# A change to a kernel

A Trainium2 kernel in raw Bass for eight cores. Each change is traced through the code before it is run; then its result is given, and at the end why.

## The inputs

From the reference program:

~~~python
kernel_name = 'mk_macaron_d1_jaxref_1024_1448ea'
def setup_inputs(seed: int = 0):
    np.random.seed(seed)
    _w = jnp.asarray
    def _L0_attn_setup():
        import jax, jax.numpy as jnp
        import numpy as np
        DIM = 1024
        DIM_HEAD = 128
        HEADS = 8
        DIM_INNER = DIM_HEAD * HEADS
        key = jax.random.key(seed)
        k_x, k_qkv, k_out = jax.random.split(key, 3)
        x = jax.random.normal(k_x, (2, 2048, DIM), dtype=jnp.float32)
        gamma = jnp.ones((DIM,), dtype=jnp.float32)
        w_qkv = jax.random.uniform(k_qkv, (DIM_INNER * 3, DIM), dtype=jnp.float32, minval=-1.0, maxval=1.0) / np.sqrt(DIM)
        w_out = jax.random.uniform(k_out, (DIM, DIM_INNER), dtype=jnp.float32, minval=-1.0, maxval=1.0) / np.sqrt(DIM_INNER)
        return {'x': x, 'gamma': gamma, 'w_qkv': w_qkv, 'w_out': w_out}
    _L0_attn_in = _L0_attn_setup()
    def _L0_ffn_setup():
        import jax, jax.numpy as jnp
        import numpy as np
        LORA_DIM = 16
        LORA_TOKEN_INDEX = 1
        B, S, D, H = (4, 2048, 1024, 4096)
        key = jax.random.key(seed)
        ks = jax.random.split(key, 6)
        x = jax.random.normal(ks[0], (B, S, D), dtype=jnp.float32)
        W1 = jax.random.normal(ks[1], (H, D), dtype=jnp.float32) * 0.02
        b1 = jnp.zeros((H,), dtype=jnp.float32)
        W2 = jax.random.normal(ks[2], (D, H), dtype=jnp.float32) * 0.02
        b2 = jnp.zeros((D,), dtype=jnp.float32)
        scale = jnp.asarray(0.001, dtype=jnp.float32)
        return {'x': x, 'W1': W1, 'b1': b1, 'W2': W2, 'b2': b2, 'scale': scale}
    _L0_ffn_in = _L0_ffn_setup()
    _d = {
        "L0_attn_x": _L0_attn_in["x"],
        "L0_attn_gamma": _L0_attn_in["gamma"],
        "L0_attn_w_qkv": _L0_attn_in["w_qkv"],
        "L0_attn_w_out": _L0_attn_in["w_out"],
        "L0_ffn_W1": _L0_ffn_in["W1"],
        "L0_ffn_b1": _L0_ffn_in["b1"],
        "L0_ffn_W2": _L0_ffn_in["W2"],
        "L0_ffn_b2": _L0_ffn_in["b2"],
        "L0_ffn_scale": _L0_ffn_in["scale"],
    }
    _x0 = _d["L0_attn_x"]
    _d["L0_attn_x"] = jax.random.normal(jax.random.fold_in(jax.random.key(seed), 1), (16, 2048, 1024), dtype=_x0.dtype)
    del _x0
    return _d
~~~

## The kernel

This version passes the check below. Parts that the changes do not touch are left out, as marked.

~~~python
import contextlib
import numpy as np
import ml_dtypes
import concourse.bass as bass
import concourse.mybir as mybir
F32 = mybir.dt.float32
BF16 = mybir.dt.bfloat16
AF = mybir.ActivationFunctionType
ALU = mybir.AluOpType
AX = mybir.AxisListType
bfnp = ml_dtypes.bfloat16
DM = 1024
S = 2048
BPC = 2
H = 4096
CC = 8
HC = 32
DH = 128
HEADS = 8
NHALF = 2
HPH = 4
SCALE_ATTN = DH ** -0.5
CUSH = 30.0
NT = 1024
LN_EPS = 1e-5
QO0, K0, V0 = 0, 5 * S, 8 * S
NSLAB = 24
SLABW = 4096
SM_B1, SM_GAM, SM_B2, SM_SCALE, SM_W = 0, HC, HC + CC, HC + 2 * CC, HC + 2 * CC + 1
def host_constants():
    c = {}
    c["ident_bf"] = np.eye(128, dtype=bfnp)
    c["mean_bf"] = np.full((128, 128), 1.0 / DM, bfnp)
    c["ones_bf"] = np.ones((128, 128), bfnp)
    c["part_bf"] = np.full((128, 128), 1.0 / 32, bfnp)
    c["mean_f32"] = np.full((128, 128), 1.0 / DM, np.float32)
    j = np.arange(128)[None, :]
    k = np.arange(128)[:, None]
    c["tri_bf"] = np.where(j >= k, 0.0, -1e30).astype(bfnp)
    cols = np.zeros((128, 6), np.float32)
    cols[:, 0] = LN_EPS
    cols[:, 1] = 1e-30
    for i in range(4):
        cols[32 * i, 2 + i] = 1.0
    c["cols_f32"] = cols
    return c
class Sig:
    def __init__(self, sem, step, known):
        self.sem, self.step, self.known = sem, step, known
        self.seen, self.n = {}, 0
    def up(self, key):
        self.n += self.step
        self.seen[key] = self.n
        return self.step
    def at(self, key):
        return self.known[key] if self.known is not None else 1
COMPUTE_SIGS = (
    "sum_mm", "sq_mm", "tr_mm", "even_mm", "h_mm", "m_mm", "proj_mm", "nrm_mm", "s_mm", "rs_mm", "pv_mm", "op_mm",
    "sq", "musq", "lnv", "rstd", "lt_ev", "odd", "gelu", "ev", "proj_ev", "nsq", "bnd_mm", "nmask", "nln", "nsqrt", "exp", "b2h",
    "add", "var", "sub", "xnd", "nmax", "nprod", "nneg", "recip", "hi", "lo", "comb", "take", "oaev", "resa", "wbt", "zero",
    "tsum", "ssum", "rad", "rap", "addp", "xnp",
)
DMA_SIGS = ("ini", "late", "xs0", "xs1", "xs2", "fl0", "fl1", "wc0", "wc1", "wc2", "last") + tuple(
    f"xl{i}" for i in range(8)) + tuple(f"st{i}" for i in range(8)) + tuple(
    f"sp{i}" for i in range(4)) + tuple(f"rl{i}" for i in range(3))
def fresh(st, seq, ti):
    return ti == 0 and not (st == "f1" and seq > 0)
def quads(st, seq, ti, p):
    if ti == 1 and p == 0:
        return [(n, nh) for nh in range(2) for n in range(3)] + [(3, 0), (3, 1)]
    if fresh(st, seq, ti) and p == 0:
        first = [(0, 0), (1, 0), (0, 1), (1, 1)]
    else:
        first = [(0, 0), (0, 1), (1, 0), (1, 1)]
    return first + [(n, nh) for n in range(2, 4) for nh in range(2)]
def next_norms(st, seq, ti):
    if ti == 0:
        return (st, seq, NT), (st, seq, NT + 512)
    if st == "f1":
        return ("at", seq, 0), ("at", seq, 512)
    if seq + 1 < BPC:
        return ("f1", seq + 1, 0), ("f1", seq + 1, 512)
    return None
AT_SLABS = [(hh, n) for hh in range(NHALF) for n in (2, 0, 1)] + [(0, 3), (1, 3)]
FEED = [(seq, st, idx) for seq in range(BPC) for st in ("f1", "f2") for idx in range(16)]
RAW_POS = (0, 1, 2, 0, 1, 0, 2, 1)
SUM_POS = {4: 2, 5: 1, 6: 0, 7: 2}
SUMS = ("S2", "S1", "S3", "S4")
PRODUCTS = ((0, "raw", 0, 0), (1, "raw", 1, 1), (0, "sum", 0, 4), (2, "sum", 1, 3),
            (0, "sum", 2, 5), (2, "sum", 3, 2), (0, "raw", 3, 6))
OUT_OF = ((0, 0), (0, 0), (0, 1), (1, 1), (1, 1), (0, 1), (1, 0))
FINAL_POS = {(0, 0): 1, (0, 1): 5, (1, 0): 6, (1, 1): 4}
NE = 6
def slot_of(st, seq, pos):
    return (pos - seq - (st == "f2")) % 3
def dram_slab(idx):
    p, n = divmod(idx, 8)
    return 2 * n + p if n < 4 else 8 + 4 * p + n - 4
def ev_no(f, ti, p, j, pos):
    return EV_NO[f, ti, p, j, pos]
EVICTED = ((0, 2, 3, 4), (0, 2, 3, 4, 6))
ON_DVE = ((1, 5, 6), (1, 5))
BIASED = (0, 2, 4, 6)
EV_KEYS = [((st, seq), ti, p, j, pos) for seq in range(BPC) for st in ("f1", "f2") for ti in range(2)
           for p in range(2) for j in range(4) for pos in EVICTED[p]]
EV_NO = {key: n for n, key in enumerate(EV_KEYS)}
AHEAD = 3
UNITS = [(h, qb) for h in range(HEADS) for qb in range(4)]
FIRST = [("v", 0, t) for t in range(8)]
# ... lines 110 to 112 left out
LATER = []
# ... lines 114 to 116 left out
HALVES = [(6, 4, 5, 5)] * 5 + [(6, 3, 4, 3), (6, 3, 3, 0), (0, 0, 6, 10)]
OPS = sum(HALVES[-1]) // 2
NORM_AFTER = (3.5, 6, 7, 7, 7, 4.5, 5, 3.5)
BOUND_AFTER = ((5.5, 7, 8.5), (10, 12, 13.5), (10.5, 12.5, 14), (10.5, 12.5, 14), (10.5, 12.5, 14), (7.5, 8.5, 9.5), (8, 9.5, 10.5),
               (6, 7.5, 8.5))
class Order:
    def __init__(self):
        self.items, self.now, self.due, self.open = [], 0.0, [], False
    def settle(self):
        later = []
        for t, item in sorted(self.due, key=lambda d: d[0]):
            held = self.open and item[0] in ("norm", "bound")
            held |= item[0] in ("bound", "root", "shift") and any(
                i[0] in ("norm", "bound", "root") and i[-1] == item[-1] for _, i in later)
            if t <= self.now and not held:
                self.items.append(item)
            else:
                later.append((t, item))
        self.due = later
    def hurry(self, ui):
        self.items += [item for t, item in self.due if item[0] in ("comb", "tail") and item[3] == ui]
        self.due = [d for d in self.due if not (d[1][0] in ("comb", "tail") and d[1][3] == ui)]
    def add(self, item, time):
        self.items.append(item)
        self.now += time
        self.settle()
    def after(self, time, item):
        self.due.append((self.now + time, item))
    def half(self, kind, h, nb, half):
        self.open = half == 0
        self.add(("op" if kind == "op" else "proj", kind, h, nb, half), 1.0)
        if half == 1 and kind in "qk":
            if h >= 2:
                self.after((6.0, 4.5, 3.0, 1.5)[nb], ("sq", kind, h, nb))
            elif nb == 3:
                for i in range(4):
                    self.after(1.5, ("sq", kind, h, i))
# ... lines 154 to 158 left out
def attn_order():
    o = Order()
    for group in FIRST:
        for half in range(2):
# ... lines 163 to 166 left out
    for ui, (h, qb) in enumerate(UNITS):
# ... lines 168 to 172 left out
        for kt in range(nkt):
            while todo and len(scored) <= AHEAD:
                u, k = todo.pop(0)
                o.add(("s",) + UNITS[u] + (k, g, u), 0.2)
                scored.append((u, k, g))
                g += 1
            u, k, gi = scored.pop(0)
            assert (u, k) == (ui, kt)
            o.add(("pv", h, qb, kt, gi, ui), 0.25)
            if kt == 1:
                o.hurry(ui - 1)
            if kt % 8 == 7 or kt == nkt - 1:
                o.add(("sum", h, qb, kt // 8, gi, ui), 0.25 * (kt % 8 + 1) / 4)
            while put < (HALVES[h][qb] * (kt + 1) + nkt - 1) // nkt:
                o.half(*(ops if h == HEADS - 1 else later).pop(0))
# ... lines 188 to 200 left out
AT_SQ_ACT = {g: ((1024, 1536)[g // 4], 2 * (g % 4)) for g in range(8)}
AT_SQ_PE = {g + 2: v for g, v in AT_SQ_ACT.items()}
AT_MEAN = {5: 1024, 9: 1536}
AT_MUSQ = {5: 1024, 9: 1536}
AT_RSTD = {6: 1024, 13: 1536}
SCHED = attn_order()
S_BANK = (0, 1, 2)
SUM_OF = {i[4]: (i[5], i[3] // 8) for i in SCHED if i[0] == "pv"}
RING = 12
LAST_G = {i[5]: i[4] for i in SCHED if i[0] == "pv"}
LAST_PROJ = [i[1:4] for i in SCHED if i[0] == "proj"][-1]
def emit(tables):
    nc = bass.Bass("TRN2", target_bir_lowering=False, dynamic_dma_scratch_size=8192)
    C = host_constants()
    xT = nc.dram_tensor("xT", [BPC, CC, 128, S], F32, kind="ExternalInput").ap()
    outT = nc.dram_tensor("outT", [BPC, CC, 128, S], F32, kind="ExternalOutput").ap()
    wall = nc.dram_tensor("wall", [NSLAB, 128, SLABW], F32, kind="ExternalInput").ap()
    smallh = nc.dram_tensor("smallh", [128, SM_W], F32, kind="ExternalInput").ap()
    kept = nc.dram_tensor("kept", [2 * BPC, 16, 128, SLABW], BF16).ap()
    consts = {k: nc.inline_tensor(v, name=k).ap() for k, v in C.items()}
    with contextlib.ExitStack() as ctx:
        def sb(name, shape, dtype):
            return ctx.enter_context(nc.sbuf_tensor(name, shape, dtype))
        R = sb("R", [128, CC * S], F32)
        arena = sb("arena", [128, HC * NT], BF16)
        xn = sb("xn", [128, CC * S], BF16)
        wb = [sb(f"wb{i}", [128, SLABW], BF16) for i in range(3)]
        tA = sb("tA", [128, 512], F32)
        tB = sb("tB", [128, 512], F32)
        rstd = sb("rstd", [128, 512], F32)
        tC = sb("tC", [128, 512], F32)
        sqt = sb("sqt", [128, 1024], BF16)
        pb = sb("pb", [128, 512 * RING], BF16)
        lt = sb("lt", [128, DM], BF16)
        oddc = [sb(f"oddc{i}", [128, 64], F32) for i in range(2)]
        small = sb("small", [128, SM_W], F32)
        b2half = sb("b2half", [128, CC], F32)
        ident = sb("ident", [128, 128], BF16)
        meanb = sb("meanb", [128, 128], BF16)
        onesb = sb("onesb", [128, 128], BF16)
        meanf = sb("meanf", [128, 128], F32)
        partb = sb("partb", [128, 128], BF16)
        tri = sb("tri", [128, 128], BF16)
        cols = sb("cols", [128, 6], F32)
        nrm = sb("nrm", [128, 2], F32)
        nrd = sb("nrd", [128, 8], F32)
        nrx = sb("nrx", [128, 4], F32)
        negm = sb("negm", [128, HEADS], F32)
        b1c = small[:, SM_B1:SM_B1 + HC]
        gamc = small[:, SM_GAM:SM_GAM + CC]
        scol = small[:, SM_SCALE:SM_SCALE + 1]
        F = [xn[:, 8192 + 4096 * i: 12288 + 4096 * i].bitcast(F32) for i in range(2)]
        nsq = [t[:, 256 * i: 256 * (i + 1)].bitcast(BF16) for t in (tC, rstd) for i in range(2)]
        hi, lo = sqt[:, 0:512], sqt[:, 512:1024]
        evt = [pb[:, 1024 * i: 1024 * (i + 1)].bitcast(F32) for i in range(4)]
        evt += [arena[:, 30720 + 1024 * i: 30720 + 1024 * (i + 1)].bitcast(F32) for i in range(2)]
        ps = [ctx.enter_context(nc.psum_tensor(f"ps{i}", [128, 512], F32)) for i in range(8)]
        p6b = ps[6][:, :].bitcast(BF16)
        g = {}
        for name in COMPUTE_SIGS:
            g[name] = Sig(ctx.enter_context(nc.semaphore(name=name)), 1, tables.get(name))
        for name in DMA_SIGS:
            g[name] = Sig(ctx.enter_context(nc.semaphore(name=name)), 16, tables.get(name))
        def rsl(cc, t0, w=512):
            return R[:, cc * S + t0: cc * S + t0 + w]
        def xsl(st, cc, n0, w=512):
            slot = (n0 // 512) if st == "at" else (n0 // 512) % 2
            c0 = slot * 4096 + cc * 512 + n0 % 512
            return xn[:, c0:c0 + w]
        def act_block(b, x, w=512):
            return arena[:, b * 4096 + x * 512: b * 4096 + x * 512 + w]
        def act_12(s, a, w=512):
            c0 = 28672 + ((s % 2) * 2 + a) * 512
            return arena[:, c0:c0 + w]
        def quarter(slot, u):
            return wb[slot][:, u * 1024:(u + 1) * 1024]
        def added(e, seq, st, oc, n0):
            pos = FINAL_POS[oc % 2, (n0 // 512) % 2]
            name = "rad" if pos in ON_DVE[1] else "rap"
            e.wait_ge(g[name].sem, g[name].at(((st, seq), n0 // NT, 1, oc // 2, pos)))
        def r_ready(e, st, seq, n0, cc):
            if st == "f1" and seq == 0:
                name = ("xs0", "xs1", "xs2", "xs2")[n0 // 512]
                e.wait_ge(g[name].sem, g[name].at(7 if name == "xs2" else 3))
            elif st == "f1":
                for c in range(CC):
                    e.wait_ge(g[f"xl{c}"].sem, g[f"xl{c}"].at((seq, n0 // NT)))
            elif st == "at":
                added(e, seq, "f1", cc, n0)
            else:
                e.wait_ge(g["resa"].sem, g["resa"].at((seq, cc, n0)))
        def on_pool(st, n0):
            return st != "at" and n0 == NT
        def normed(e, st, seq, n0, cc):
            name = "xnp" if on_pool(st, n0) else "xnd"
            e.wait_ge(g[name].sem, g[name].at((st, seq, n0, cc)))
        def qcol(h, nb):
            return (QO0 + h * S if h < 5 else V0 + (h - 5) * S) + nb * 512
        def kcol(h, t0):
            return K0 + (h % 3) * S + t0
        def vcol(hh, kt):
            return V0 + hh * 4 * S + kt * 512
        def ln_places(st, n0):
            if (st, n0) == ("at", 1536):
                return tB, tA, rstd, 6, 4
            if (st, n0) in (("f1", 0), ("f1", NT), ("at", 0), ("f2", 512), ("f2", NT)):
                return tB, tA, rstd, 6, 7
            return tC, tC, tC, 5, 7
        def ln_temps(st, n0):
            if st == "at" and n0 < 1536:
                return F[n0 // NT][:, 0:512], F[n0 // NT][:, 512:1024]
            if st == "at" or st == "f2" and n0 < NT:
                return evt[0], evt[1]
            return tB, tA
        def summed_on_dve(st, seq, n0):
            return (st, seq) == ("f1", 0) and n0 < NT or st == "at" and n0 >= NT
        def odd_at(st, seq):
            return oddc[(2 * seq + (st == "f2")) % 2]
# ... lines 319 to 334 left out
        def at_released(seq, m):
            if m >= 6:
                return "op_mm", (seq, 3, CC - 1)
            hh, n = AT_SLABS[m]
            half = [i[1:4] for i in SCHED if i[0] == "proj" and i[1] == "qkv"[n]
                    and i[2] // (1 if n == 2 else 4) == hh]
            return "proj_mm", (seq,) + half[-1]
        def stored(e, feed, n_over):
            seq, st, idx = feed
            e.wait_ge(g[f"sp{n_over % 4}"].sem, g[f"sp{n_over % 4}"].at((seq, st, n_over)))
        def attn_slab(e, seq, hh, n):
            m = AT_SLABS.index((hh, n))
            slot = slot_of("at", seq, m)
            e.wait_ge(g[f"wc{slot}"].sem, g[f"wc{slot}"].at((seq, m)))
            return wb[slot]
        def tensor_program(pe):
            freed = {}
            def bank_free(b):
                if b in freed:
                    name, key = freed[b]
                    pe.wait_ge(g[name].sem, g[name].at(key))
            def ln_mean(st, seq, n0):
                k = (st, seq, n0)
                src, _, _, b, _ = ln_places(st, n0)
                bank_free(b)
                name = "add" if summed_on_dve(st, seq, n0) else "addp"
                pe.wait_ge(g[name].sem, g[name].at((k, 6)))
                pe.matmul(ps[b][:, :], meanf[:, :], src[:, :], start=True, stop=True).then_inc(
                    g["sum_mm"].sem, g["sum_mm"].up(k))
                freed[b] = ("sub", (k, CC - 1))
            def ln_square(st, seq, n0, cc):
                k = (st, seq, n0)
                b = ln_places(st, n0)[4]
                if cc == 0:
                    bank_free(b)
                pe.wait_ge(g["sq"].sem, g["sq"].at((k, cc)))
                pr = cc % 2
                pe.matmul(ps[b][:, :], meanb[:, :], sqt[:, pr * 512:(pr + 1) * 512], start=(cc == 0),
                          stop=(cc == CC - 1)).then_inc(g["sq_mm"].sem, g["sq_mm"].up((k, cc)))
                freed[b] = ("var", k)
            def turn_tokens(st, seq):
                normed(pe, st, seq, 0, CC - 1)
                bank_free(6)
                for cc in range(CC):
                    i = pe.transpose(p6b[0:16, cc * 128:(cc + 1) * 128], xsl(st, cc, 1, 16), ident[:, :])
                i.then_inc(g["tr_mm"].sem, g["tr_mm"].up((st, seq)))
                freed[6] = ("lt_ev", (st, seq))
            def even_row(feed, half):
                seq, st, idx = feed
                p, n = divmod(idx, 8)
                pe.wait_ge(g["lt_ev"].sem, g["lt_ev"].at((st, seq)))
                bank_free(4)
                if n < 4:
                    row = lt[:, p * 512:(p + 1) * 512]
                else:
                    row = lt[:, half * 512:(half + 1) * 512].rearrange("t (o s) -> t s o", s=4)
                pe.matmul(ps[4][:, :], ident[:, 2 * n:2 * n + 1].broadcast_to([128, 128]), row, start=True,
                          stop=True).then_inc(g["even_mm"].sem, g["even_mm"].up((feed, half)))
                freed[4] = ("wbt", (feed, half if n >= 4 else 1))
            def weights(st, seq, ti, p, n, half):
                if ti == 0:
                    pe.wait_ge(g["wbt"].sem, g["wbt"].at(((seq, st, 8 * p + n), half)))
                elif half == 0:
                    rl = g[f"rl{slot_of(st, seq, RAW_POS[n])}"]
                    pe.wait_ge(rl.sem, rl.at((seq, st, 8 * p + n)))
# ... lines 400 to 470 left out
            def start():
                for cc in range(CC):
                    ln_square("f1", 0, 0, cc)
                ln_mean("f1", 0, 0)
                for cc in range(CC):
                    ln_square("f1", 0, 512, cc)
                turn_tokens("f1", 0)
                even_row((0, "f1", 0), 0)
                ln_mean("f1", 0, 512)
            def attn(seq):
                wo = {}
                def out_projection(qb, oc, b, f0, f1):
# ... lines 483 to 491 left out
                    if f1 == 2 * HPH:
                        m.then_inc(g["op_mm"].sem, g["op_mm"].up((seq, qb, oc)))
                        freed[b] = ("resa", (seq, oc, qb * 512))
                pe.wait_ge(g["late"].sem, g["late"].at("all"))
                turn, scoring, groups = 0, False, 0
                for item in SCHED:
# ... lines 498 to 501 left out
                    if what == "proj":
# ... lines 503 to 523 left out
                        if half == 1:
                            m.then_inc(g["proj_mm"].sem, g["proj_mm"].up((seq, kind, h, nb)))
                            freed[b] = ("proj_ev", (seq, kind, h, nb))
                            turn += 1
                    elif what == "op":
                        _, _, qb, oc, half = item
                        if half == 0:
                            bank_free(b)
                        out_projection(qb, oc, b, 4 * half, 4 * half + 4)
                        turn += half
                    elif what == "norm":
                        _, kind, h = item
                        bank_free(b)
# ... lines 537 to 541 left out
                        turn += 1
                    elif what == "bound":
                        h = item[1]
                        bank_free(b)
# ... lines 546 to 549 left out
                        turn += 1
                    elif what == "s":
                        _, h, qb, kt, gi, ui = item
                        if not scoring:
# ... lines 554 to 580 left out
                            g["pv_mm"].sem, g["pv_mm"].up((seq, gi)))
                        freed[ob] = ("oaev", (seq, ui))
                    elif what == "sum":
                        _, h, qb, batch, gi, ui = item
                        if batch == 0:
                            bank_free(5)
                        last = min(8 * batch + 7, 4 * qb + 3)
                        for kt in range(8 * batch, last + 1):
                            j = kt % 4
                            w0 = 128 * max(0, kt - 4 * qb)
                            p0 = ((gi - last + kt) % RING) * 512
                            if qb == 0:
                                m = pe.matmul(ps[5][:, w0:512], onesb[:, :], pb[:, p0 + w0:p0 + 512], start=(kt == 0),
                                              stop=(kt == 3))
                            else:
                                m = pe.matmul(ps[5][32 * j:32 * j + 32, w0:512], onesb[:, 0:32],
                                              pb[:, p0 + w0:p0 + 512], start=(kt < 4), stop=(kt >= 4 * qb))
                        m.then_inc(g["rs_mm"].sem, g["rs_mm"].up((seq, ui, batch)))
                        freed[5] = ("take", (seq, ui))
                    elif what == "comb":
                        _, h, qb, ui = item
                        pe.wait_ge(g["hi"].sem, g["hi"].at((seq, ui)))
# ... lines 603 to 606 left out
                for qb in range(4):
                    for oc in range(CC):
# ... lines 609 to 625 left out
                        if n == 25:
                            even_row((seq, "f2", 0), 0)
            pe.wait_ge(g["ini"].sem, g["ini"].at("all"))
            for seq in range(BPC):
                if seq == 0:
# ... lines 631 to 634 left out
        def scalar_program(act):
            held = {}
            def free(name):
                for s, k in held.get(name, ()):
                    act.wait_ge(g[s].sem, g[s].at(k))
            def ln_square(st, seq, n0, cc):
                k = (st, seq, n0)
                r_ready(act, st, seq, n0, cc)
                pr = cc % 2
                free(f"sqt{pr}")
                act.activation(sqt[:, pr * 512:(pr + 1) * 512], rsl(cc, n0), AF.Square).then_inc(
                    g["sq"].sem, g["sq"].up((k, cc)))
                held[f"sqt{pr}"] = [("sq_mm", (k, cc))]
            def ln_musq(st, seq, n0):
                k = (st, seq, n0)
                _, mus, _, b, _ = ln_places(st, n0)
                if mus is tA:
                    free("tA")
                act.wait_ge(g["sum_mm"].sem, g["sum_mm"].at(k))
                act.activation(mus[:, :], ps[b][:, :], AF.Square).then_inc(g["musq"].sem, g["musq"].up(k))
            def ln_rstd(st, seq, n0):
# ... lines 656 to 663 left out
                act.activation(dev[:, :], dev[:, :], AF.Exp, scale=-0.5).then_inc(g["rstd"].sem, g["rstd"].up(k))
                last = [("xnp" if on_pool(st, n0) else "xnd", (st, seq, n0, CC - 1))]
                if (st, n0) != ("at", NT):
                    held["tA"] = last
                    held["rstd"] = last
            def ln_squares(st, seq, n0, cc0=0, cc1=CC):
                for cc in range(cc0, cc1):
                    ln_square(st, seq, n0, cc)
            def tokens(st, seq):
                free("lt")
                act.wait_ge(g["zero"].sem, g["zero"].at(0))
                act.wait_ge(g["tr_mm"].sem, g["tr_mm"].at((st, seq)))
                act.copy(lt[0:16, :], p6b[0:16, :]).then_inc(g["lt_ev"].sem, g["lt_ev"].up((st, seq)))
                free(f"odd{(2 * seq + (st == 'f2')) % 2}")
                odd = xn[:, 0:4096].rearrange("p (c t) -> p c t", c=CC)[:, :, 2:17:2].rearrange("p c i -> p i c")
                act.mul(odd_at(st, seq)[:, :].rearrange("p (i c) -> p i c", c=CC), odd, scol).then_inc(
                    g["odd"].sem, g["odd"].up((st, seq)))
                last = (seq, st, 15)
                held["lt"] = [("even_mm", (last, 1))]
                held[f"odd{(2 * seq + (st == 'f2')) % 2}"] = [("wbt", (last, 1))]
            def front(st, seq):
                ln_squares(st, seq, 0)
                ln_musq(st, seq, 0)
                ln_rstd(st, seq, 0)
                ln_squares(st, seq, 512)
                tokens(st, seq)
                ln_musq(st, seq, 512)
                ln_rstd(st, seq, 512)
# ... lines 692 to 745 left out
            def attn(seq):
                turn, scoring, groups = 0, False, 0
                for item in SCHED:
# ... lines 749 to 755 left out
                    if what == "proj" and item[4] == 1:
# ... lines 757 to 761 left out
                        if kind == "q":
                            if h >= 5 and nb == 0:
                                act.wait_ge(g["pv_mm"].sem, g["pv_mm"].at((seq, LAST_G[15])))
                            i = act.mul(arena[:, qcol(h, nb):qcol(h, nb) + 512], ps[b][:, :], float(SCALE_ATTN))
                        elif kind == "k":
                            if h >= 3 and nb == 0:
                                act.wait_ge(g["pv_mm"].sem, g["pv_mm"].at((seq, LAST_G[4 * (h - 3) + 3])))
                            i = act.copy(arena[:, kcol(h, nb * 512):kcol(h, nb * 512) + 512], ps[b][:, :])
                        else:
# ... lines 771 to 780 left out
                        groups += 1
                    elif what == "root":
                        h = item[1]
                        act.wait_ge(g["nprod"].sem, g["nprod"].at((seq, h, 1)))
# ... lines 785 to 787 left out
                        act.activation(nrx[:, 3:4], nrx[:, 3:4], AF.Exp, scale=0.5).then_inc(
                            g["nsqrt"].sem, g["nsqrt"].up((seq, h)))
                    elif what == "s":
                        _, h, qb, kt, gi, ui = item
                        w0 = 128 * max(0, kt - 4 * qb)
# ... lines 793 to 795 left out
                        if gi >= RING:
                            act.wait_ge(g["rs_mm"].sem, g["rs_mm"].at((seq,) + SUM_OF[gi - RING]))
                        act.wait_ge(g["s_mm"].sem, g["s_mm"].at((seq, gi)))
                        act.activation(pb[:, p0 + w0:p0 + 512], ps[S_BANK[gi % 3]][:, w0:512], AF.Exp,
                                       bias=negm[:, h:h + 1]).then_inc(g["exp"].sem, g["exp"].up((seq, gi)))
                held["rstd"] = [("nrm_mm", (seq, "k", HEADS - 1))]
                held["sqt0"] = held["sqt1"] = [("comb", (seq, 31))]
                front("f2", seq)
            act.wait_ge(g["ini"].sem, g["ini"].at("all"))
            for seq in range(BPC):
                if seq == 0:
# ... lines 807 to 812 left out
        def vector_program(dve):
            held = {}
            def free(name):
                for s, k in held.get(name, ()):
                    dve.wait_ge(g[s].sem, g[s].at(k))
            def ln_add(st, seq, n0, j):
# ... lines 819 to 829 left out
                else:
                    dve.wait_ge(g["add"].sem, g["add"].at((k, j - 1)))
                    i = dve.tensor_add(t[:, :], t[:, :], rsl(j + 1, n0))
                i.then_inc(g["add"].sem, g["add"].up((k, j)))
            def ln_sum(st, seq, n0):
                for j in range(7):
                    ln_add(st, seq, n0, j)
            def ln_var(st, seq, n0):
                k = (st, seq, n0)
                dve.wait_ge(g["musq"].sem, g["musq"].at(k))
                dve.wait_ge(g["sq_mm"].sem, g["sq_mm"].at((k, CC - 1)))
                _, mus, _, _, b = ln_places(st, n0)
                dve.tensor_sub(mus[:, :], ps[b][:, :], mus[:, :]).then_inc(g["var"].sem, g["var"].up(k))
            def ln_one(st, seq, n0, cc):
                k = (st, seq, n0)
                _, _, dev, b, _ = ln_places(st, n0)
                if cc == 0:
                    dve.wait_ge(g["rstd"].sem, g["rstd"].at(k))
                    free("tB")
                    free("xn")
                t = ln_temps(st, n0)[cc % 2]
                if cc >= 2:
                    normed(dve, st, seq, n0, cc - 2)
                dve.tensor_sub(t[:, :], rsl(cc, n0), ps[b][:, :]).then_inc(g["sub"].sem, g["sub"].up((k, cc)))
                held["tB"] = [("xnp" if on_pool(st, n0) else "xnd", (st, seq, n0, CC - 1))]
                if dev is tC:
                    held["tC"] = held["tB"]
                if on_pool(st, n0):
                    return
                dve.wait_ge(g["sub"].sem, g["sub"].at((k, cc)))
                if st == "at":
                    i = dve.scalar_tensor_tensor(xsl(st, cc, n0), t[:, :], gamc[:, cc:cc + 1], dev[:, :], ALU.mult,
                                                 ALU.mult)
                else:
                    i = dve.tensor_mul(xsl(st, cc, n0), t[:, :], dev[:, :])
                i.then_inc(g["xnd"].sem, g["xnd"].up((st, seq, n0, cc)))
            def ln_apply(st, seq, n0):
                for cc in range(CC):
                    ln_one(st, seq, n0, cc)
            def make(feed, half):
                seq, st, idx = feed
                p, n = divmod(idx, 8)
                if half == 0 or n >= 4:
                    dve.wait_ge(g["even_mm"].sem, g["even_mm"].at((feed, half)))
                if half == 0:
                    dve.wait_ge(g["odd"].sem, g["odd"].at((st, seq)))
                    last = released(st, seq, 0, p, n)
                    if last is not None:
                        dve.wait_ge(g[last[0]].sem, g[last[0]].at(last[1]))
                    over = {1: 8 * p - 1, 3: 8 * p, 4: 8 * p + 1, 5: 8 * p + 3}.get(n, -1)
                    if over >= 0:
                        stored(dve, feed, over)
                dve.wait_ge(g[f"fl{half}"].sem, g[f"fl{half}"].at(feed))
                odd = odd_at(st, seq)
                wt = wb[slot_of(st, seq, RAW_POS[n])]
                for k in range(4):
                    cc = 4 * half + k if n < 4 else 4 * p + k
                    c0 = (4 * half + k) * 512
                    i = dve.scalar_tensor_tensor(wt[:, c0:c0 + 512], ps[4][:, :], odd[:, n * 8 + cc: n * 8 + cc + 1],
                                                 F[half][:, k * 512:(k + 1) * 512], ALU.mult, ALU.add)
                i.then_inc(g["wbt"].sem, g["wbt"].up((feed, half)))
            def make_slab(feed):
                make(feed, 0)
                make(feed, 1)
            def weight_sum(f, ti, p, n, what):
                st, seq = f
                raw, sums = slot_of(st, seq, RAW_POS[n]), slot_of(st, seq, SUM_POS[n])
                feed = (seq, st, 8 * p + n)
                u = SUMS.index(what)
                if what == "S1":
                    if ti == 0:
                        dve.wait_ge(g["wbt"].sem, g["wbt"].at((feed, 1)))
                        stored(dve, feed, 8 * p + (2 if n == 4 else n - 1))
                    else:
                        dve.wait_ge(g[f"rl{raw}"].sem, g[f"rl{raw}"].at((seq, st, 8 * p + n)))
                    if n == 4:
                        dve.wait_ge(g["h_mm"].sem, g["h_mm"].at((f, ti, p, 2, 1, 3)))
                if n > 4 and what == "S1":
                    dve.wait_ge(g["ssum"].sem, g["ssum"].at((f, ti, p, n - 1, "S4")))
                if n > 4 and what in ("S1", "S2", "S4"):
                    dve.wait_ge(g["m_mm"].sem, g["m_mm"].at((f, ti, p, n - 5, {"S2": 0, "S1": 1, "S4": 6}[what])))
                x, y, op = {"S1": (quarter(raw, 2), quarter(raw, 3), ALU.add),
                            "S3": (quarter(raw, 0), quarter(raw, 2), ALU.subtract),
                            "S2": (quarter(sums, 1), quarter(raw, 0), ALU.subtract),
                            "S4": (quarter(raw, 1), quarter(sums, 0), ALU.subtract)}[what]
                if what in ("S2", "S4"):
                    dve.wait_ge(g["ssum"].sem, g["ssum"].at((f, ti, p, n, "S1" if what == "S2" else "S2")))
                dve.tensor_tensor(quarter(sums, u), x, y, op).then_inc(g["ssum"].sem, g["ssum"].up((f, ti, p, n, what)))
            def weight_sums(f, ti, p, n):
                for what in ("S1", "S3", "S2"):
                    weight_sum(f, ti, p, n, what)
            def act_sums(f, ti, p, s):
                b11, b21, b22, t1, t2, t3, t4 = (act_block(b, 2 * s, 1024) for b in (0, 1, 2, 3, 4, 5, 6))
                b12 = act_12(s, 0, 1024)
                dve.wait_ge(g["gelu"].sem, g["gelu"].at((f, ti, p, s, 1, 3)))
                dve.tensor_sub(t3, b22, b12).then_inc(g["tsum"].sem, g["tsum"].up((f, ti, p, s, "T3")))
                dve.tensor_sub(t1, b12, b11).then_inc(g["tsum"].sem, g["tsum"].up((f, ti, p, s, "T1")))
                dve.wait_ge(g["tsum"].sem, g["tsum"].at((f, ti, p, s, "T3")))
                dve.tensor_add(t2, t3, b11).then_inc(g["tsum"].sem, g["tsum"].up((f, ti, p, s, "T2")))
                dve.wait_ge(g["tsum"].sem, g["tsum"].at((f, ti, p, s, "T2")))
                dve.tensor_sub(t4, b21, t2).then_inc(g["tsum"].sem, g["tsum"].up((f, ti, p, s, "T4")))
            def residual_add(f, ti, p, j, pos):
                st, seq = f
                oc, nh = 2 * j + OUT_OF[pos][0], OUT_OF[pos][1]
                r = rsl(oc, ti * NT + nh * 512)
                key = (f, ti, p, j, pos)
                if pos in (1, 5):
                    dve.wait_ge(g["rap"].sem, g["rap"].at((f, ti, p, j, {1: 0, 5: 2}[pos])))
                dve.wait_ge(g["m_mm"].sem, g["m_mm"].at(key))
                b = 3 if PRODUCTS[pos][0] == 0 and j % 2 == 1 else PRODUCTS[pos][0]
                dve.scalar_tensor_tensor(r, ps[b][:, :], 0.5, r, ALU.mult, ALU.add).then_inc(
                    g["rad"].sem, g["rad"].up(key))
            def ffn(st, seq):
                f = (st, seq)
                for ti in range(2):
                    norms = next_norms(st, seq, ti)
                    for p in range(2):
# ... lines 947 to 976 left out
                        if a and not new:
                            apply = [[(a, c) for c in range(4)], [(a, c) for c in range(4, 8)],
                                     [(b, c) for c in range(4)], [(b, c) for c in range(4, 8)]]
                        elif a:
                            apply = [[], [(a, c) for c in range(3)], [(a, c) for c in range(3, 6)],
                                     [(a, c) for c in range(6, 8)]]
# ... lines 983 to 1013 left out
            def start():
                ln_sum("f1", 0, 0)
                ln_var("f1", 0, 0)
                ln_apply("f1", 0, 0)
                ln_sum("f1", 0, 512)
                make_slab((0, "f1", 0))
            def attn(seq):
                def residual(qb, oc, b):
                    dve.wait_ge(g["op_mm"].sem, g["op_mm"].at((seq, qb, oc)))
                    dve.tensor_add(rsl(oc, qb * 512), rsl(oc, qb * 512), ps[b][:, :]).then_inc(
                        g["resa"].sem, g["resa"].up((seq, oc, qb * 512)))
# ... lines 1025 to 1035 left out
                for item in SCHED:
# ... lines 1037 to 1042 left out
                    if what == "proj":
                        turn += item[4]
                    elif what == "op" and item[4] == 1:
                        turn += 1
                        residual(item[2], item[3], b)
                    elif what == "sq":
                        _, kind, h, nb = item
                        dve.wait_ge(g["proj_ev"].sem, g["proj_ev"].at((seq, kind, h, nb)))
# ... lines 1051 to 1054 left out
                        dve.tensor_mul(nsq[nb], arena[:, c0:c0 + 512], arena[:, c0:c0 + 512]).then_inc(
                            g["nsq"].sem, g["nsq"].up((seq, kind, h, nb)))
                    elif what == "norm":
                        _, kind, h = item
                        w = "qk".index(kind)
# ... lines 1060 to 1068 left out
                        held["nrd"] = (seq, h)
                    elif what == "bound":
                        h = item[1]
                        turn += 1
# ... lines 1073 to 1076 left out
                        dve.tensor_mul(nrx[:, 2:3], nrx[:, 0:1], nrx[:, 1:2]).then_inc(
                            g["nprod"].sem, g["nprod"].up((seq, h, 1)))
                    elif what == "shift":
                        h = item[1]
                        dve.wait_ge(g["nsqrt"].sem, g["nsqrt"].at((seq, h)))
                        if seq > 0:
                            dve.wait_ge(g["exp"].sem, g["exp"].at((seq - 1, LAST_G[31])))
                        dve.tensor_scalar(negm[:, h:h + 1], nrx[:, 3:4], -1.01, float(CUSH), ALU.mult,
                                          ALU.add).then_inc(g["nneg"].sem, g["nneg"].up((seq, h)))
                    elif what == "split":
                        _, h, qb, ui = item
                        dve.wait_ge(g["rs_mm"].sem, g["rs_mm"].at((seq, ui, qb // 2)))
                        dve.tensor_copy(hi, ps[5][:, :]).then_inc(g["hi"].sem, g["hi"].up((seq, ui)))
                        dve.wait_ge(g["hi"].sem, g["hi"].at((seq, ui)))
                        dve.tensor_sub(lo, ps[5][:, :], hi).then_inc(g["lo"].sem, g["lo"].up((seq, ui)))
                    elif what == "tail":
                        _, h, qb, ui = item
                        rec = tA if ui % 2 == 0 else tB
# ... lines 1095 to 1097 left out
                        if qb == 0:
                            dve.wait_ge(g["rs_mm"].sem, g["rs_mm"].at((seq, ui, 0)))
                        else:
                            dve.wait_ge(g["comb"].sem, g["comb"].at((seq, ui)))
# ... lines 1102 to 1104 left out
                        dve.wait_ge(g["recip"].sem, g["recip"].at((seq, ui)))
                        dve.wait_ge(g["pv_mm"].sem, g["pv_mm"].at((seq, LAST_G[ui])))
                        dve.tensor_mul(arena[:, o0:o0 + 512], ps[3 + ui % 2][:, :], rec[:, :]).then_inc(
                            g["oaev"].sem, g["oaev"].up((seq, ui)))
# ... lines 1109 to 1111 left out
                for qb in range(4):
                    for oc in range(CC):
# ... lines 1114 to 1127 left out
                        if n >= 28:
                            ln_one("f2", seq, 512, n - 28)
            dve.wait_ge(g["ini"].sem, g["ini"].at("all"))
            for seq in range(BPC):
                if seq == 0:
# ... lines 1133 to 1136 left out
        def gpsimd_program(pool):
# ... lines 1138 to 1153 left out
            def ln_scale(st, seq, n0, cc):
                t = ln_temps(st, n0)[cc % 2]
                dev = ln_places(st, n0)[2]
                pool.wait_ge(g["sub"].sem, g["sub"].at(((st, seq, n0), cc)))
                pool.tensor_mul(xsl(st, cc, n0), t[:, :], dev[:, :]).then_inc(
                    g["xnp"].sem, g["xnp"].up((st, seq, n0, cc)))
            def residual_add(f, ti, p, j, pos):
                st, seq = f
                oc, nh = 2 * j + OUT_OF[pos][0], OUT_OF[pos][1]
                r = rsl(oc, ti * NT + nh * 512)
                key = (f, ti, p, j, pos)
                if pos == 4:
                    pool.wait_ge(g["rap"].sem, g["rap"].at((f, ti, p, j, 3)))
                elif p == 1:
                    name, before = {0: ("rad", 1), 2: ("rad", 5), 3: ("rap", 4), 6: ("rad", 6)}[pos]
                    pool.wait_ge(g[name].sem, g[name].at((f, ti, 0, j, before)))
                pool.wait_ge(g["ev"].sem, g["ev"].at(key))
                pool.tensor_add(r, r, evt[ev_no(*key) % NE][:, :]).then_inc(g["rap"].sem, g["rap"].up(key))
            def attn_weights(seq, m):
                slot = slot_of("at", seq, m)
                if m < 3:
                    sig, key = "m_mm", (("f1", seq), 1, 1) + ((2, 5), (3, 6), (3, 5))[m]
                else:
                    sig, key = at_released(seq, m - 3)
                pool.wait_ge(g[sig].sem, g[sig].at(key))
                ld = g[f"wc{slot}"]
                pool.dma_start(wb[slot][:, :], wall[16 + 4 * AT_SLABS[m][0] + AT_SLABS[m][1]],
                               max_dma_last_dim=4096).then_inc(ld.sem, ld.up((seq, m)))
            def store(seq, ti, oc):
                added(pool, seq, "f2", oc, ti * NT)
                added(pool, seq, "f2", oc, ti * NT + 512)
                st = g[f"st{oc}"]
                pool.dma_start(outT[seq][oc][:, ti * NT:(ti + 1) * NT], rsl(oc, ti * NT, NT)).then_inc(
                    st.sem, st.up((seq, ti)))
            def refill(seq, ti, oc):
                st, ld = g[f"st{oc}"], g[f"xl{oc}"]
                pool.wait_ge(st.sem, st.at((seq, ti)))
                pool.dma_start(rsl(oc, ti * NT, NT), xT[seq + 1][oc][:, ti * NT:(ti + 1) * NT]).then_inc(
                    ld.sem, ld.up((seq + 1, ti)))
            def ffn(st, seq):
                f = (st, seq)
                for ti in range(2):
                    norms = next_norms(st, seq, ti)
                    for p in range(2):
# ... lines 1198 to 1204 left out
                        if st == "f1" and seq > 0 and ti == 0 and p == 0:
                            pool.wait_ge(g["wbt"].sem, g["wbt"].at(((seq, "f1", 2), 1)))
                            for oc in range(CC):
                                refill(seq - 1, 1, oc)
# ... lines 1209 to 1241 left out
        def sync_program(sp):
            R3 = R[:, :].rearrange("p (cc s) -> p cc s", cc=CC)
            def x_block(blk):
                for c in range(4):
                    s = g[f"xs{blk}"]
                    sp.dma_start(R3[:, 2 * c:2 * c + 2, blk * 512:(blk + 1) * 512],
                                 xT[0][2 * c:2 * c + 2, :, blk * 512:(blk + 1) * 512].rearrange(
                                     "c p s -> p c s")).then_inc(s.sem, s.up(c))
            x_block(0)
            ini = g["ini"]
            for dst, src in ((meanb, consts["mean_bf"]), (meanf, consts["mean_f32"]), (cols, consts["cols_f32"]),
                             (ident, consts["ident_bf"]), (small, smallh)):
                sp.dma_start(dst[:, :], src).then_inc(ini.sem, ini.up("all"))
            def keep(feed):
                seq, st, idx = feed
                sp.wait_ge(g["wbt"].sem, g["wbt"].at((feed, 1)))
                sg = g[f"sp{idx % 4}"]
                slot = slot_of(st, seq, RAW_POS[idx % 8])
                sp.dma_start(kept[2 * seq + (st == "f2")][idx], wb[slot][:, :]).then_inc(sg.sem, sg.up(feed))
            def again(seq, st, idx):
                p, n = divmod(idx, 8)
                sig, key = released(st, seq, 1, p, n)
                sp.wait_ge(g[sig].sem, g[sig].at(key))
                stored(sp, (seq, st, idx), idx)
                if idx < 3:
                    over = (13, 15, 14)[idx]
                    stored(sp, (seq, st, over), over)
                slot = slot_of(st, seq, RAW_POS[n])
                ld = g[f"rl{slot}"]
                sp.dma_start(wb[slot][:, :], kept[2 * seq + (st == "f2")][idx]).then_inc(ld.sem, ld.up((seq, st, idx)))
            for k, feed in enumerate(FEED):
                seq, st, idx = feed
                if k == 1:
                    x_block(1)
                    late = g["late"]
                    for dst, src in ((onesb, consts["ones_bf"]), (partb, consts["part_bf"]), (tri, consts["tri_bf"])):
                        sp.dma_start(dst[:, :], src).then_inc(late.sem, late.up("all"))
                if 2 <= k < 2 + CC:
                    s = g["xs2"]
                    sp.dma_start(rsl(k - 2, NT, NT), xT[0][k - 2][:, NT:S]).then_inc(s.sem, s.up(k - 2))
                for half in range(2):
                    if k > 0:
                        sp.wait_ge(g["wbt"].sem, g["wbt"].at((FEED[k - 1], half)))
                    if st == "f2" and idx == 0:
                        sp.wait_ge(g["proj_mm"].sem, g["proj_mm"].at((seq,) + LAST_PROJ))
                    ld = g[f"fl{half}"]
                    sp.dma_start(F[half][:, :], wall[dram_slab(idx)][:, half * 2048:(half + 1) * 2048]).then_inc(
                        ld.sem, ld.up(feed))
                if idx > 0:
                    keep(FEED[k - 1])
                if idx == 15:
                    keep(feed)
                    for i in range(16):
                        again(seq, st, i)
            last = g["last"]
            for oc in range(CC):
                for nh in range(2):
                    n0 = NT + nh * 512
                    added(sp, BPC - 1, "f2", oc, n0)
                    sp.dma_start(outT[BPC - 1][oc][:, n0:n0 + 512], rsl(oc, n0)).then_inc(last.sem, last.up((oc, nh)))
            sp.wait_ge(last.sem, last.n)
        with nc.Block() as block:
            block.tensor(tensor_program)
            block.scalar(scalar_program)
            block.vector(vector_program)
            block.gpsimd(gpsimd_program)
            block.sync(sync_program)
        counts = {name: s.seen for name, s in g.items()}
    return nc, counts
def build():
    _, counts = emit({})
    nc, _ = emit(counts)
    return nc
def weight_slabs(w_qkv, w_out, w1, w2):
    f32 = np.float32
    out = np.empty((NSLAB, 128, SLABW), f32)
    out[0:8] = np.asarray(w1, f32).reshape(8, 512, CC, 128).transpose(0, 3, 2, 1).reshape(8, 128, SLABW)
    out[8:16] = np.asarray(w2, f32).reshape(4, 2, 128, 4, 2, 2, 2, 128).transpose(4, 0, 7, 1, 5, 6, 3, 2).reshape(8, 128, SLABW)
    qkv = np.asarray(w_qkv, f32).reshape(3, 2, 512, CC, 128).transpose(1, 0, 4, 3, 2).reshape(2, 3, 128, SLABW)
    wo = np.asarray(w_out, f32).reshape(DM, 2, 4, 128).transpose(1, 3, 2, 0).reshape(2, 128, SLABW)
    for hh in range(NHALF):
        out[16 + hh * 4:19 + hh * 4] = qkv[hh]
        out[19 + hh * 4] = wo[hh]
    return out
def shard_inputs(L0_attn_x, L0_attn_gamma, L0_attn_w_qkv, L0_attn_w_out,
                 L0_ffn_W1, L0_ffn_b1, L0_ffn_W2, L0_ffn_b2, L0_ffn_scale):
    f32 = np.float32
    com = {
        "wall": weight_slabs(L0_attn_w_qkv, L0_attn_w_out, L0_ffn_W1, L0_ffn_W2),
        "smallh": np.ascontiguousarray(np.concatenate([
            np.asarray(L0_ffn_b1, f32).reshape(HC, 128).T,
# ... lines 1333 to 1344 left out
def gather_outputs(results):
    outs = []
    for r in results:
        o = np.asarray(r["outT"]).reshape(BPC, DM, S).transpose(0, 2, 1)
        outs.append(o)
    return np.ascontiguousarray(np.concatenate(outs, axis=0))
from concourse.bass_utils import run_bass_kernel_spmd
def kernel(**inputs):
    maps = shard_inputs(**inputs)
    nc = build()
    res = run_bass_kernel_spmd(nc, maps, core_ids=list(range(8)))
    return gather_outputs(res.results)
~~~

## The check

Each version is built for the chip and then run in the instruction-level simulator with its race detector on. The run must end, and the outputs must be finite and agree with the reference within bounds. A version can fail by a data race, a semaphore race, a deadlock, NaN or inf, wrong values, a read of memory that it has not written, or a refusal by the build. The simulator fills memory that was never written with NaN and refuses most reads of bytes that still belong to an earlier tile.

## Change 1, to the kernel above

~~~diff
--- before.py
+++ after.py
@@ -250,6 +250,7 @@
         gamc = small[:, SM_GAM:SM_GAM + CC]
         scol = small[:, SM_SCALE:SM_SCALE + 1]
         F = [xn[:, 8192 + 4096 * i: 12288 + 4096 * i].bitcast(F32) for i in range(2)]
+        F_ahead = pb[:, 2048:6144].bitcast(F32)
         nsq = [t[:, 256 * i: 256 * (i + 1)].bitcast(BF16) for t in (tC, rstd) for i in range(2)]
         hi, lo = sqt[:, 0:512], sqt[:, 512:1024]
         evt = [pb[:, 1024 * i: 1024 * (i + 1)].bitcast(F32) for i in range(4)]
@@ -272,6 +273,8 @@
         def act_12(s, a, w=512):
             c0 = 28672 + ((s % 2) * 2 + a) * 512
             return arena[:, c0:c0 + w]
+        def f32_half(feed, half):
+            return F_ahead if feed[1:] == ("f2", 1) and half == 0 else F[half]
         def quarter(slot, u):
             return wb[slot][:, u * 1024:(u + 1) * 1024]
         def added(e, seq, st, oc, n0):
@@ -886,7 +889,7 @@
                     cc = 4 * half + k if n < 4 else 4 * p + k
                     c0 = (4 * half + k) * 512
                     i = dve.scalar_tensor_tensor(wt[:, c0:c0 + 512], ps[4][:, :], odd[:, n * 8 + cc: n * 8 + cc + 1],
-                                                 F[half][:, k * 512:(k + 1) * 512], ALU.mult, ALU.add)
+                                                 f32_half(feed, half)[:, k * 512:(k + 1) * 512], ALU.mult, ALU.add)
                 i.then_inc(g["wbt"].sem, g["wbt"].up((feed, half)))
             def make_slab(feed):
                 make(feed, 0)
@@ -1280,12 +1283,16 @@
                     s = g["xs2"]
                     sp.dma_start(rsl(k - 2, NT, NT), xT[0][k - 2][:, NT:S]).then_inc(s.sem, s.up(k - 2))
                 for half in range(2):
-                    if k > 0:
-                        sp.wait_ge(g["wbt"].sem, g["wbt"].at((FEED[k - 1], half)))
+                    if (st, idx, half) == ("f2", 1, 0):
+                        sp.wait_ge(g["pv_mm"].sem, g["pv_mm"].at((seq, LAST_G[31])))
+                        sp.wait_ge(g["rs_mm"].sem, g["rs_mm"].at((seq, 31, 1)))
+                    elif k > 0:
+                        user = FEED[k - 2] if (st, idx, half) == ("f2", 2, 0) else FEED[k - 1]
+                        sp.wait_ge(g["wbt"].sem, g["wbt"].at((user, half)))
                     if st == "f2" and idx == 0:
                         sp.wait_ge(g["proj_mm"].sem, g["proj_mm"].at((seq,) + LAST_PROJ))
                     ld = g[f"fl{half}"]
-                    sp.dma_start(F[half][:, :], wall[dram_slab(idx)][:, half * 2048:(half + 1) * 2048]).then_inc(
+                    sp.dma_start(f32_half(feed, half)[:, :], wall[dram_slab(idx)][:, half * 2048:(half + 1) * 2048]).then_inc(
                         ld.sem, ld.up(feed))
                 if idx > 0:
                     keep(FEED[k - 1])
~~~

### Trace

1. The hunks, in order.
   - `F_ahead = pb[:, 2048:6144].bitcast(F32)`: a new f32 view of `pb`.
   - `f32_half(feed, half)`: returns `F_ahead` for `feed[1:] == ("f2", 1)` with half 0, otherwise `F[half]`.
   - `make`: the DVE operand `F[half]` becomes `f32_half(feed, half)`. Its wait on `fl{half}` is unchanged.
   - `sync_program`: for ("f2", 1, half 0) the wait on `wbt` of the previous feed is replaced by waits on `pv_mm` at `(seq, LAST_G[31])` and `rs_mm` at `(seq, 31, 1)`. For ("f2", 2, half 0) the `wbt` key moves from `FEED[k - 1]` to `FEED[k - 2]`. The DMA destination becomes `f32_half(feed, half)`, and the semaphore stays `fl{half}`.

2. Shape and space. `pb` is `[128, 512 * RING]` with `RING = 12`, so 6144 bf16 columns. Columns 2048:6144 are 4096 bf16, or 8192 bytes, or 2048 f32. The DMA source is `half * 2048:(half + 1) * 2048`, also 2048 f32 columns, and `make` slices `k * 512` for k = 0..3. The sizes agree. No allocation grows. The operand is an f32 SBUF tensor beside `ps[4]`, as `F[0]` was; only one tensor input is in PSUM.

3. Keys. `pv_mm` is raised with `up((seq, gi))`, and `LAST_G[31]` is the last gi of unit 31. `rs_mm` is raised with `up((seq, ui, batch))`; unit 31 is (7, 3), whose kt runs 0..15, so batch 1 exists. In the first pass `known` is None and `at` returns 1. Both lookups resolve in the second pass.

4. Question: does the early load overwrite live probabilities? Columns 2048:6144 are ring slots 4..11. Their writer is the `exp` activation into `pb[:, p0 + w0:p0 + 512]`; their readers are the "pv" and "sum" matmuls. Unit 31 is last, and the load waits on both its last pv and its last sum batch. The Trainium skill's TensorE page says that matmuls start and complete in program order, so earlier reads are finished too, and each `exp` precedes its pv. This is closed by the two new waits.

5. Question: who else uses these bytes during the early load? `evt[0]` to `evt[3]` are `pb` columns 0:4096, so `evt[2]` and `evt[3]` (2048:4096) overlap `F_ahead`. `ln_temps` for f2 with `n0 < NT` returns `evt[0], evt[1]`, columns 0:2048, which do not touch it.
   Evictions use `evt[ev_no(*key) % NE]`. Each (st, seq) has 2 * (4*4 + 4*5) = 72 keys, and 72 % 6 = 0, so f2 starts again at `evt[0]`. Its first key to reach `evt[2]` is (ti 0, p 0, j 0, pos 3), a product. That product uses slab n = 4 or later, while `weights` for slab n = 1 makes PE wait on `wbt` of feed 1. An eviction that follows `m_mm` thus follows the DVE read of `F_ahead`. The ACT eviction lines are left out, but they evict `m_mm` results, so the overlap shows no fault in the printed lines.

6. Question: is F[0] reused safely for feed 2? Feed 0's half 0 was read from F[0], and feed 1's was read from `F_ahead`. The load for idx 2 half 0 waits on `wbt` at `(FEED[k - 2], 0)`, which is feed 0. At idx 3 the user is `FEED[k - 1]`, feed 2. As for buffer bytes, this closes.

7. Question: does SP stall for ever on the new waits? The PE's pv and sum matmuls belong to `SCHED`, before `even_row((seq, "f2", 0), 0)` in the later loop at `n == 25`. The printed dependencies of those matmuls do not include any f2 feed. SP waits later work only, so no cycle appears.

8. The semaphore `fl0` next. In the old code, the load of feed k half 0 waited on `wbt` of feed k-1 half 0. DVE raises that only after `dve.wait_ge(g[f"fl{half}"].sem, g[f"fl{half}"].at(feed))`, so the previous DMA on `fl0` had fully landed before the next was issued. At most one DMA per `fl` semaphore was in flight. The removed wait carried that ordering as well as the buffer release.

9. Numbers for seq 0. `FEED` places f2 idx 0 at k = 16, so `fl0.at((0, "f2", 0))` = 17 * 16 = 272, idx 1 = 288 and idx 2 = 304. Before k = 16, `wbt` of ("f1", 15) half 0 shows `fl0` = 256.
   At k = 16 SP waits for `LAST_PROJ` and issues DMA A into `F[0]`, raising `fl0` from 256 towards 272. It then issues the half 1 load on `fl1`. At k = 17 half 0 SP waits on `pv_mm` and `rs_mm`, then issues DMA B into `F_ahead`, also raising `fl0` by 16.

10. Question: does anything make A land before B is issued? SP never waits on `fl0`. The PE matmuls behind `pv_mm` and `rs_mm` do not read F or wait on `fl0`. The only waiter on `fl0` is DVE in `make`. For feed (0, "f2", 0) half 0 it first waits on `even_mm`, which PE produces at `n == 25` after all of `SCHED`, hence after the pv and sum matmuls that release B. So DVE's consumption of A cannot order A before B. A long attention tail between them makes it likely that A is done in time, but that is only timing.

11. Question: does the shared queue order the increments? The Trainium skill's DMA page says that a DMA runs on up to 16 engines finishing independently, each posting its own +1. It also says that with two DMAs in flight on one semaphore, a wait for the first total can pass on early increments of the second. Both transfers cover 128 partitions. With, say, 12 increments from A and 4 from B, `fl0` reads 272, `make((0, "f2", 0), 0)` proceeds, and four engines' share of `F[0]` may still be stale. The wait at 272 can therefore be met by different increments.

12. The same happens a second time. DMA C for idx 2 half 0 (also `fl0`, target 304) waits only on `wbt` of feed 0 half 0, which proves 272 and not 288. The half 1 path at k = 17 waits on `wbt` of feed 0 and `keep` adds no wait on `fl0`. So B and C can also be in flight together, with DVE's wait at 288 ambiguous. Seq 1 repeats both. `fl1` keeps its `FEED[k - 1]` wait and stays one at a time.

13. Weighing. Buffer lifetimes of `F_ahead` and `F[0]`, keys and progress hold on the printed lines. The unordered increments of `fl0` exist on every schedule, because no dependency separates A's completion from B's issue. The partial read of `F[0]` is the possible data consequence, secondary to the semaphore fault. The forecast is a semaphore race on `fl0` at the f2 idx 0 feed of seq 0.

Verdict before the run: it fails with a semaphore race (chance of passing: 8 in 100).

### Result

The version failed with a semaphore race.

~~~text
SemaphoreRace: DVE (I-24162) waits for semaphore $155 fl0 >= 272, which can be met by SP (I-29003) (incremented it to 272) and also by SP (I-29009) (incremented it to 288): on hardware the wait may pass after either.
~~~

## Trying a fix

Steps 10 to 12 found this fault. The message's DVE wait is `make((0, "f2", 0), 0)` at 272; SP I-29003 is DMA A, I-29009 is DMA B. Giving B its own semaphore cures both A against B and B against C, and keeps the early load.

~~~diff
--- before.py
+++ after.py
@@ -61,5 +61,5 @@
     "tsum", "ssum", "rad", "rap", "addp", "xnp",
 )
-DMA_SIGS = ("ini", "late", "xs0", "xs1", "xs2", "fl0", "fl1", "wc0", "wc1", "wc2", "last") + tuple(
+DMA_SIGS = ("ini", "late", "xs0", "xs1", "xs2", "fl0", "fl1", "fla", "wc0", "wc1", "wc2", "last") + tuple(
     f"xl{i}" for i in range(8)) + tuple(f"st{i}" for i in range(8)) + tuple(
     f"sp{i}" for i in range(4)) + tuple(f"rl{i}" for i in range(3))
@@ -274,4 +274,6 @@
             c0 = 28672 + ((s % 2) * 2 + a) * 512
             return arena[:, c0:c0 + w]
+        def f32_sig(feed, half):
+            return g["fla"] if feed[1:] == ("f2", 1) and half == 0 else g[f"fl{half}"]
         def f32_half(feed, half):
             return F_ahead if feed[1:] == ("f2", 1) and half == 0 else F[half]
@@ -883,5 +885,6 @@
                     if over >= 0:
                         stored(dve, feed, over)
-                dve.wait_ge(g[f"fl{half}"].sem, g[f"fl{half}"].at(feed))
+                landed = f32_sig(feed, half)
+                dve.wait_ge(landed.sem, landed.at(feed))
                 odd = odd_at(st, seq)
                 wt = wb[slot_of(st, seq, RAW_POS[n])]
@@ -1292,5 +1295,5 @@
                     if st == "f2" and idx == 0:
                         sp.wait_ge(g["proj_mm"].sem, g["proj_mm"].at((seq,) + LAST_PROJ))
-                    ld = g[f"fl{half}"]
+                    ld = f32_sig(feed, half)
                     sp.dma_start(f32_half(feed, half)[:, :], wall[dram_slab(idx)][:, half * 2048:(half + 1) * 2048]).then_inc(
                         ld.sem, ld.up(feed))
~~~

On `fl0`, C now follows A directly, and its wait on `wbt` of feed 0 half 0 proves that A landed. `fla` counts 16 in seq 0 and 32 in seq 1; the later `wbt` waits on SP separate the two loads. Semaphores rise from 84 to 85. The remaining risk is an unprinted use of `pb` columns 2048:6144 that the first fault hid, which the printed lines make unlikely. Chance of passing: 90 in 100.

The patched version passed the check.

The run confirms that the build accepts the separate `fla` count and that no second fault shows in the simulator; the patched version was not run on a chip. The patch cures the fault: the increment and DVE's wait both move. It adds no wait and gives up neither the early load nor any other part of the change. The printed lines show no other place to mend. The forecast's view of unprinted uses of `pb` stays an inference.

## Why change 1 failed

The rule comes from the Trainium skill's DMA page: two DMAs in flight must not share one semaphore where a wait is for the first one's count alone, because their per-engine increments mix. Before the change, `g["wbt"].at((FEED[k - 1], half))` protected these lines, since DVE raises it only after its own wait for the previous load. On a chip, the mixed count would not show that `F[0]` has landed, so `make` may read stale weights; that outcome was not run.

The trace in hindsight. The forecast before the first run was right. Steps 8 to 11 decided it: the removed `wbt` wait had also kept `fl0` to one DMA in flight.

In step 5, pos 3 is the third key, `evt[2]`. That its product uses slab n = 4 or later agrees with the `m_mm` keys in `weight_sum`, but the matmul lines themselves are left out. The patched version keeps `F_ahead`, so its pass supports the reuse in the simulator.

Step 12's second pair, 288 against 304, is not in the message, which names only the first pair. The patched version lacks it, since idx 1 no longer raises `fl0`.

To carry over. When a DMA is issued earlier by replacing its buffer-release wait, check whether that wait also kept the previous DMA on the same completion semaphore from still being in flight; a separate buffer does not separate the counts.
